# A change to a kernel

A Trainium2 kernel in raw Bass. Each change is traced through the code before it is run; then its result is given, and at the end why.

## The inputs

From the reference program:

~~~python
kernel_name = 'mk_gnn_ffn_d2_gnn_r32_ca5d2a'
~~~

The reference program's inputs, by name, type and shape:

~~~text
x: float32 [3125, 256]
src: int32 [50000]
dst: int32 [50000]
edge_weight: float32 [50000]
L0_gnn_weight: float32 [256, 256]
L0_ffn_router_w: float32 [8, 256]
L0_ffn_w1: float32 [8, 682, 256]
L0_ffn_w2: float32 [8, 256, 682]
L0_ffn_w3: float32 [8, 682, 256]
L1_gnn_W: float32 [256, 256]
L1_gnn_b: float32 [256]
L1_ffn_gamma: float32 [256]
L1_ffn_beta: float32 [256]
L1_ffn_Wr: float32 [256, 8]
L1_ffn_br: float32 [8]
L1_ffn_W1: float32 [8, 256, 512]
L1_ffn_b1: float32 [8, 512]
L1_ffn_W2: float32 [8, 512, 256]
L1_ffn_b2: float32 [8, 256]
~~~

## The kernel

This version passes the check below. Parts that the changes do not touch are left out, as marked.

~~~python
import concourse.bass as bass
from concourse import mybir
from contextlib import ExitStack
FP32 = mybir.dt.float32
FP16 = mybir.dt.float16
BF16 = mybir.dt.bfloat16
I32 = mybir.dt.int32
ALU = mybir.AluOpType
ACT = mybir.ActivationFunctionType
AX = mybir.AxisListType
P = 128
NODES, C = 3125, 256
EDGES = 50000
NT = 26
FULL = NODES // P
REST = NODES - FULL * P
ROWS = NT * P
NB = FULL + 1
EC = 392
ELAST = EDGES - (P - 1) * EC
PADKEY = NT * P
NCH = 416
RANK_AT = 6
GU = 16
HT = NCH // GU
CP = 176
SLOTS = P * NCH
# ... lines 28 to 32 left out
H0C = 6
H0R = H0 - 5 * P
H1 = 512
TT = 56
TP = 4
# ... lines 38 to 45 stand in the diff
CLAMPED = "table() limits the offsets to those of the last tile or expert before they are stored"
class Chain:
    def __init__(self, eng, sem):
        self.eng, self.sem, self.n, self.i, self.per, self.start = eng, sem, 0, None, 0, 0
    def __call__(self, ins, wait=True):
        ins.then_inc(self.sem, 1)
        self.n += 1
        if wait:
            self.sync()
    def at(self):
        if self.i is None:
            return self.n
        return self.i * self.per + (self.start + self.n)
    def sync(self, lag=0):
        self.eng.wait_ge(self.sem, self.at() - lag)
    def loop(self, count, per, body, lo=0, at_block=False):
        if lo == 0:
            body(0)
            lo = 1
        entry = self.n
        with (whole_block if at_block else plain_loop)(self.eng, lo, count) as i:
            self.n, self.i, self.per, self.start = 0, i, per, entry - lo * per
            body(i)
            assert self.n == per, (self.n, per)
            self.i, self.n = None, entry + (count - lo) * per
def after(eng, sem, value):
    if isinstance(value, int) and value <= 0:
        return
    eng.wait_ge(sem, value)
def whole_block(eng, lo, count):
    return eng.bass.Fori(lo, count, engines=bass.OrderedEngineSet([eng.engine]), head_slot={eng.engine: 0})
def turns(eng, count, body, peel=1, at_block=False):
    for i in range(peel):
        body(i)
    with (whole_block if at_block else plain_loop)(eng, peel, count) as i:
        body(i)
def plain_loop(eng, lo, count):
    return eng.Fori(lo, count)
def gnn_moe_program(nc, x_in, src, dst, edge_weight, w_gnn0, router0, w1_0, w2_0, w3_0,
                    w_gnn1, b_gnn1, gamma, beta, wr1, br1, w1_1, b1_1, w2_1, b2_1, out):
    ctx = ExitStack()
    with ctx:
        def sb(name, shape, dt=FP32):
            return ctx.enter_context(nc.sbuf_tensor(name, shape, dt))
        def sem(name):
            return ctx.enter_context(nc.semaphore(name))
# ... lines 92 to 96 left out
        xn_t = dram("xn_t", (ROWS, C))
        sorted_t = [dram("sorted0_t", (SLOTS, 3)), dram("sorted1_t", (SLOTS + NCH, 2))]
        kept_t = dram("kept_t", (P, 4 * EC))
        y_t = [dram("y0_t", (TT * P, C)), dram("y1_t", (TT * P, C))]
        tables = [support_t, u1_t, u2_t]
        X = sb("X", [P, NT * C])
        A = sb("A", [P, NT * C])
        W = sb("W", [P, 34112])
        S = sb("S", [P, 6 * C])
        iota_f = sb("iota_f", [P, P])
        ident = sb("ident", [P, P])
        below = sb("below", [P, P])
        ones = sb("ones", [P, P])
        iota_h = sb("iota_h", [P, NCH], FP16)
        pcol = sb("pcol", [P, 1])
        low_s = [sb("low0", [P, NCH]), sb("low1", [P, NCH])]
        idx_s = [sb("idx0", [P, NCH], I32), sb("idx1", [P, NCH], I32)]
        wgt_s = sb("wgt_s", [P, NCH])
        goff_sb = sb("goff_sb", [33, NCH + 2], I32)
        goff = [goff_sb[0:1, :], goff_sb[32:33, :]]
        dinv = sb("dinv", [P, NT])
        dinv2 = sb("dinv2", [P, NT])
        mv = sb("mv", [P, NT, 2])
# ... lines 120 to 127 stand in the diff
        def slots(area, at):
            return area[:, at:at + TP * C].rearrange("p (s c) -> p s c", s=TP)
        ot = slots(S, 0)
        exp_out = slots(S, 0)
        def earr(k):
            return X[:, k * EC:(k + 1) * EC]
        key_f, low_f, oth_f, wh_f, wm_f, wl_f, lane_f, chunk_f, pos_f, t1_f, t2_f = [earr(k) for k in range(11)]
        key_i, oth_i, t1_i, t2_i = [earr(k).bitcast(I32) for k in range(11, 15)]
        w_f = earr(15)
        assert 16 * EC <= NT * C
        words0 = X[:, 11 * EC:11 * EC + 3 * CP].rearrange("p (t w) -> p t w", w=3)
        back0 = X[:, 0:3 * NCH].rearrange("p (t w) -> p t w", w=3)
        behind0 = X[0:NB, 6 * EC:6 * EC + NCH]
        K0 = GU * C + 4 * P
        kept = X[:, K0:K0 + 4 * EC]
        words1 = kept[:, 0:2 * EC].rearrange("p (t w) -> p t w", w=2)
        place1 = kept[:, 2 * EC:3 * EC].bitcast(I32)
        key1 = kept[:, 3 * EC:4 * EC]
        ta1, tb1, pos1 = [S[:, k * EC:(k + 1) * EC] for k in range(3)]
        behind1 = S[0:NB, 0:NCH]
        oc = A[:, 0:SU * NCH // 2].bitcast(BF16).rearrange("p (s n) -> p s n", s=SU)
        LO = SU * NCH // 2
# ... lines 150 to 154 left out
        ZW = NCH // 4
# ... lines 156 to 164 left out
        rwT = sb("rwT", [P, 2, E8])
# ... lines 166 to 183 left out
        rows1 = wslice(GU * C)
        oh1 = wslice(4 * P)
        rows0 = X[:, 0:GU * C]
        oh0 = X[:, GU * C:GU * C + 4 * P]
        hop_rows = [r.rearrange("p (g c) -> p g c", g=GU) for r in (rows0, rows1, rows1)]
# ... lines 189 to 194 left out
        inv_tile = [S[:, INV + k * NB * TT // 2:INV + (k + 1) * NB * TT // 2].bitcast(FP16).rearrange("p (t n) -> p t n", t=NB)
                    for k in range(2)]
        xs = A[:, 0:2 * C].rearrange("p (s c) -> p s c", s=2)
# ... lines 198 to 202 left out
        yg = A[:, 0:2 * TP * C].rearrange("p (s k c) -> p s k c", s=TP, k=2)
        keptA = A[:, 3412:3412 + 4 * EC]
        words1A = keptA[:, 0:2 * EC].rearrange("p (t w) -> p t w", w=2)
        place1A = keptA[:, 2 * EC:3 * EC].bitcast(I32)
        key1A = keptA[:, 3 * EC:4 * EC]
        back1 = A[:, 5000:5000 + 2 * NCH].rearrange("p (t w) -> p t w", w=2)
# ... lines 209 to 223 left out
        gate = sb("gate", [P, 2, NT])
        gath_i = sb("gath_i", [P, 2, NT], I32)
        token_of = sb("token_of", [P, TT], I32)
        eoff = sb("eoff", [1, TT], I32)
# ... lines 228 to 231 left out
        i1 = small[:, 128:154].bitcast(I32)
        i2 = small[:, 160:186].bitcast(I32)
        est = S[0:1, 0:TT]
        ecount = S[0:1, TT:2 * TT]
        const_ready = sem("const_ready")
        dve_step = sem("dve_step")
        act_step = sem("act_step")
        pool_step = sem("pool_step")
        x_half_loaded = [sem(f"x_half{h}_loaded") for h in range(2)]
        wg0_loaded = sem("wg0_loaded")
        edges_loaded = [sem("edges0_loaded"), sem("edges1_loaded")]
        sorted_zeroed = sem("sorted_zeroed")
        ranked = [sem("ranked0"), sem("ranked1")]
        placed = [[sem(f"placed{k}_{h}") for h in range(2)] for k in range(2)]
        placed_back = [sem("placed0_back"), sem("placed1_back")]
        kept_stored = sem("kept_stored")
        relu_added = sem("relu_added")
        xn_stored = [[sem(f"xn{m}_stored{h}") for h in range(2)] for m in range(2)]
        token_onehots = sem("token_onehots")
        token_mm = sem("token_mm")
        token_ready = sem("token_ready")
# ... lines 253 to 261 left out
        small_mm_out = sem("small_mm_out")
        x_reloaded = sem("x_reloaded")
        hops_added = [sem(f"hop{h}_added") for h in range(3)]
        hops_mm = [sem(f"hop{h}_mm") for h in range(3)]
# ... lines 266 to 272 stand in the diff
        sort_weighted = sem("sort_weighted")
        sort_mm = sem("sort_mm")
        sort_ready = [sem(f"sort{k}_ready") for k in range(2)]
        proj = [{n: sem(f"proj{k}_{n}") for n in ("xn", "tr", "xt", "mm", "ev")} for k in range(4)]
# ... lines 277 to 282 left out
        ffn = [{n: sem(f"ffn{m}_{n}") for n in ("tx", "fT", "h", "act", "hh", "th", "hT", "y", "ys", "bias")} for m in range(2)]
        xs_loaded = [[sem(f"xs{m}_loaded{s}") for s in range(2)] for m in range(2)]
        ys_stored = [[sem(f"ys{m}_stored{s}") for s in range(2)] for m in range(2)]
        y_gathered = [[sem(f"y{m}_gathered{s}") for s in range(TP)] for m in range(2)]
        comb_used = [sem(f"comb{m}_used") for m in range(2)]
# ... lines 288 to 290 left out
        def tile(ap3, t):
            if isinstance(t, int):
                return ap3[:, t, :]
            return ap3[:, bass.ds(t, 1), :].rearrange("p a c -> p (a c)")
        def col(ap2, t):
            return ap2[:, bass.ds(t, 1)] if not isinstance(t, int) else ap2[:, t:t + 1]
        def stores_of(h):
            return 16 * (FT + (1 if h < TR // 2 else 0))
        ON_DVE, ON_PE = (mybir.EngineType.DVE,), (mybir.EngineType.PE,)
        def in_registers(engine, row, lo, n, most):
            part = row[0:1, lo:lo + n] if isinstance(lo, int) else row[0:1, bass.ds(lo, n)]
            _, regs = nc.values_load_multi_w_load_instructions(part, engines=engine, min_val=0, max_val=most,
                                                              skip_runtime_bounds_check_because=CLAMPED)
            return regs
        def load_edges(eng, arr, vec, done):
            eng.dma_start(arr[0:P - 1, :], vec[0:(P - 1) * EC].rearrange("(p t) -> p t", t=EC)).then_inc(done, 16)
            eng.dma_start(arr[P - 1:P, 0:ELAST], vec[(P - 1) * EC:EDGES].rearrange("(p t) -> p t", p=1)).then_inc(done, 16)
        @block.sync
        def _(sp):
            def load_x(to):
                sp.dma_start(to[:, 0:NI, :], x_in[0:NI * P, :].rearrange("(t p) c -> p t c", p=P)).then_inc(x_half_loaded[0], 16)
# ... lines 312 to 319 left out
            for k in range(2):
                w = 3 - k
                sp.dma_start(sorted_t[k][0:SLOTS, :].rearrange("(p n) w -> p (n w)", p=P).rearrange("p (n m) -> p n m", m=ZW),
                             zero.rearrange("p (a m) -> p a m", a=1).to_broadcast([P, 4 * w, ZW])
                             ).then_inc(sorted_zeroed, 16)
            def store_tiles(table, from_slots, ready, done):
                rows = table.rearrange("(t p) c -> p t c", p=P)
                def turn(i, halves=2):
                    for h in range(halves):
                        q = TP * i + 2 * h
                        sp.wait_ge(ready, q + 2)
                        sp.nop(nofuse=True)
                        sp.dma_start(rows[:, q:q + 2, :] if isinstance(q, int) else rows[:, bass.ds(q, 2), :],
                                     from_slots[:, 2 * h:2 * h + 2, :]).then_inc(done[h], 16)
                turns(sp, FT, turn)
# ... lines 335 to 341 stand in the diff
            load_edges(sp, place1, dst, edges_loaded[1])
            load_edges(sp, ta1.bitcast(I32), src, edges_loaded[1])
            sp.wait_ge(ranked[1], 1)
            sp.dma_start(kept_t, kept).then_inc(kept_stored, 16)
            sp.wait_ge(kept_stored, 16)
            sp.wait_ge(hops_added[0], NCH)
# ... lines 348 to 351 left out
            def mixture(m):
                yr = y_t[m].rearrange("(t p) c -> t p c", p=P)
                def store(q, s):
                    sp.wait_ge(ffn[m]["ys"], q + 1)
                    sp.nop(nofuse=True)
                    row = yr[q, :, :] if isinstance(q, int) else yr[bass.ds(q, 1), :, :].rearrange("t p c -> (t p) c")
                    sp.dma_start(row, ys[:, s, :]).then_inc(ys_stored[m][s], 16)
                with sp.Fori(0, TT // 2) as i:
                    for s in range(2):
                        store(2 * i + s, s)
# ... lines 362 to 368 stand in the diff
            sp.dma_start(bg, b_gnn1.rearrange("(a n) -> a n", a=1).to_broadcast([P, C])).then_inc(gnn1_loaded, 16)
            for k in range(2):
                sp.dma_start(gamT[:, k:k + 1], gamma[k * P:(k + 1) * P].rearrange("(p a) -> p a", a=1)).then_inc(gnn1_loaded, 16)
                sp.dma_start(betT[:, k:k + 1], beta[k * P:(k + 1) * P].rearrange("(p a) -> p a", a=1)).then_inc(gnn1_loaded, 16)
            sp.dma_start(wr_s, wr1.rearrange("(k p) e -> p k e", p=P)).then_inc(gnn1_loaded, 16)
            sp.dma_start(br_s, br1.rearrange("(a n) -> a n", a=1).to_broadcast([P, E8])).then_inc(gnn1_loaded, 16)
            for h in (1, 2):
                for half in range(2):
                    sp.wait_ge(hop_start[h], half + 1)
                    sp.dma_start(tables[h].rearrange("(t p) c -> p t c", p=P)[:, half * NI:(half + 1) * NI, :],
                                 a3[:, half * NI:(half + 1) * NI, :]).then_inc(hop_table[h], 16)
                if h == 1:
                    W1v = W1b.rearrange("p (e k n) -> p e k n", e=E8, k=2)
                    W2v = W2b.rearrange("p (e k n) -> p e k n", e=E8, k=4)
                    for e in range(E8):
                        sp.wait_ge(hops_mm[1], (e + 1) * (NCH // (E8 + 2)))
# ... lines 385 to 388 left out
            store_tiles(xn_t, xn[3], proj[3]["xn"], xn_stored[1])
            mixture(1)
            assert FT * TP == FULL
            for i in range(FT):
                sp.wait_ge(comb_used[1], TP * (i + 1))
                sp.dma_start(out[TP * i * P:TP * (i + 1) * P, :].rearrange("(t p) c -> p t c", p=P),
                             x3[:, TP * i:TP * (i + 1), :]).then_inc(out_done, 16)
            sp.wait_ge(comb_used[1], NT)
            sp.dma_start(out[FULL * P:NODES, :], x3[0:REST, FULL, :]).then_inc(out_done, 16)
            sp.wait_ge(out_done, 16 * (FT + 1))
            sp.wait_ge(sorted_zeroed, 32)
            for s in range(2):
                sp.wait_ge(support_out[s], stores_of(s))
                for m in range(2):
                    sp.wait_ge(ys_stored[m][s], 16 * TT // 2)
                    sp.wait_ge(xn_stored[m][s], stores_of(s))
            for h in (1, 2):
                sp.wait_ge(hop_table[h], 32)
        @block.gpsimd
        def _(pool):
# ... lines 409 to 498 stand in the diff
            pool.wait_ge(hop_table[1], 32)
            hop(1)
            pool.wait_ge(hop_table[2], 32)
            hop(2)
# ... lines 503 to 505 left out
        def _(pe):
            def project(k, rhs, n):
                sm = proj[k]
                def product(q, s):
                    pe.wait_ge(sm["xt"], q + 1)
                    after(pe, sm["ev"], q - (TP - 1))
# ... lines 512 to 515 left out
                def turn(i, tiles=TP):
                    for s in range(tiles):
                        q = TP * i + s
                        pe.wait_ge(sm["xn"], q + 1)
                        after(pe, sm["xt"], q - (TP - 1))
                        for b in range(2):
                            last = nc.tensor.transpose(ps[:, s, b * P:(b + 1) * P], xn[k][:, s, b * P:(b + 1) * P], ident[:, :])
                        last.then_inc(sm["tr"], 1)
                    if not (isinstance(i, int) and i == 0):
                        for s in range(TP):
                            product(TP * (i - 1) + s, s)
                turns(pe, FT, turn, peel=2)
                turn(FT, TR)
                for s in range(TR):
                    product(TP * FT + s, s)
# ... lines 531 to 534 left out
            def buckets_behind(k, below_t):
                pe.wait_ge(small_mm_in, k)
                nc.tensor.matmul(ps[0:33, 7, 64:64 + NCH], ones[0:NB, 0:33], below_t, start=True, stop=True).then_inc(small_mm_out, 1)
            def invert(m):
                for k in range(2):
                    pe.wait_ge(token_onehots, 2 * m + k + 1)
                    for t in range(NB):
                        last = nc.tensor.matmul(ps[:, 6, 0:TT], inv_lane[k][:, t, :], inv_tile[k][:, t, :],
                                                start=(k == 0 and t == 0), stop=(k == 1 and t == NB - 1), skip_group_check=True)
                    last.then_inc(token_mm, 1)
            def prep(e):
                for w in range(2):
                    pe.wait_ge(raw_loaded[w], e * 32 + 32)
                    for b in range(2):
                        after(pe, raw_copied, e * 12 + 2 * b + (2 if w else -6))
# ... lines 550 to 556 left out
                after(pe, raw_copied, e * 12)
# ... lines 558 to 580 left out
            def sort_columns(i):
                for s in range(SU):
# ... lines 583 to 585 left out
                    start = isinstance(i, int) and s == 0
                    for j in range(5):
                        piece = Lh[:, s, j, :] if j < 2 else Lb[:, s, j - 1, :]
                        last = nc.tensor.matmul(ps[:, j, 0:NCH], piece, oc[:, s, :],
                                                start=start, stop=not start, skip_group_check=True)
                    last.then_inc(sort_mm, 1)
            def hop(h):
                rows, oh = hop_rows[h], hop_oh[h]
                def turn(i):
                    for g in range(GU):
                        q = GU * i + g
                        pe.wait_ge(row_gathered[g], i * 16 + (16 * HT * h + 16))
                        pe.wait_ge(hops_oh[h], q + 1)
                        after(pe, hops_added[h], q - 3)
                        nc.tensor.matmul(ps[:, g % 4, 0:C], oh[:, g % 4, :], rows[:, g, :],
                                         start=True, stop=True).then_inc(hops_mm[h], 1)
                if h == 0:
                    turns(pe, RANK_AT, turn)
# ... lines 604 to 606 left out
                    with pe.Fori(RANK_AT + 1, HT) as i:
                        turn(i)
                else:
                    turns(pe, HT, turn)
            def mixture(m):
                sm = ffn[m]
# ... lines 613 to 615 left out
                def turn_x(q, s, i):
                    pe.wait_ge(xs_loaded[m][s], i * 16 + 16)
                    for b in range(2):
                        last = nc.tensor.transpose(ps[:, 6, b * P:(b + 1) * P], xs[:, s, b * P:(b + 1) * P], ident[:, :])
                    last.then_inc(sm["tx"], 1)
# ... lines 621 to 626 left out
                def up(q, e):
                    pe.wait_ge(sm["fT"], q + 1)
                    if m == 0:
                        for part in range(4):
                            for b in range(2):
                                at = b * 2 * H0 + part * HALF
                                last = nc.tensor.matmul(ps[:, part, 0:HALF], fT[:, b * P:(b + 1) * P],
                                                        W13[:, bass.ds(e * W13N + at, HALF)], start=(b == 0), stop=(b == 1))
# ... lines 635 to 640 left out
                def down(q, e, count=None):
# ... lines 642 to 644 left out
                    if count is not None:
                        pe.wait_ge(counted_onehot, count + 1)
# ... lines 647 to 656 left out
                def turn(i, last=False):
                    for s in range(2):
                        q = 2 * i + s
                        first = isinstance(i, int) and i == 0 and s == 0
                        if not first:
                            turn_h(q - 1)
                        up(q, expert(q))
                        if not (last and s == 1):
                            turn_x(q + 1, 1 - s, i + s)
                        if not first:
                            down(q - 1, expert(q - 1), i if m == 0 and s == 1 else None)
                turn_x(0, 0, 0)
                turns(pe, TT // 2 - 1, turn)
                turn(TT // 2 - 1, last=True)
                turn_h(TT - 1)
                down(TT - 1, expert(TT - 1))
            pe.wait_ge(raw_copied, 12 * E8)
            turns(pe, (EC - CP) // SU, sort_columns)
            hop(0)
# ... lines 676 to 686 left out
            hop(1)
            hop(2)
# ... lines 689 to 697 left out
        def _(act):
            AF = nc.scalar.activation
            def evacuation(q, s, n):
                act.wait_ge(proj[0]["mm"], q + 1)
                after(act, support_out[s // 2], n * 16)
                AF(ot[:, s, :], ps[:, TP + s, 0:C], ACT.Copy).then_inc(proj[0]["ev"], 1)
            def exps(q, s, n):
                act.wait_ge(proj[2]["ev"], q + 1)
                after(act, act_step, q - (TP - 2))
                AF(exp_out[:, s, :], tile(a3, q), ACT.Exp, bias=col(rstd, q), accum_out=col(dinv2, q)).then_inc(act_step, 1)
            def project(k, evacuate=None):
                late = 2 if k == 2 else 1
                sm = proj[k]
                def turn(i, tiles=TP):
                    for s in range(tiles):
                        q = TP * i + s
                        act.wait_ge(sm["tr"], q + 1)
                        after(act, sm["mm"], q - (TP - 1))
                        if k == 3:
                            scale_shift(xT[k][:, s, :], ps[:, s, 0:C]).then_inc(sm["xt"], 1)
                        else:
                            AF(xT[k][:, s, :], ps[:, s, 0:C], ACT.Copy).then_inc(sm["xt"], 1)
                    if evacuate and not (isinstance(i, int) and i < late):
                        for s in range(TP):
                            evacuate(TP * (i - late) + s, s, i - late)
                turns(act, FT, turn, peel=3)
                turn(FT, TR)
                if evacuate:
                    for i in range(FT + 1 - late, FT + 1):
                        for s in range(TP if i < FT else TR):
# ... lines 728 to 736 left out
            def load_raw(part, e):
                if part < 2:
                    t = (w1_0, w3_0)[part]
                    tv = t[e, :, :] if isinstance(e, int) else t[bass.ds(e, 1), :, :].rearrange("a h c -> (a h) c")
                    act.dma_start(raw13[:, part, 0:5, :], tv[0:5 * P, :].rearrange("(j p) c -> p j c", p=P)).then_inc(raw_loaded[part], 16)
                    act.dma_start(raw13[0:H0R, part, 5, :], tv[5 * P:H0, :]).then_inc(raw_loaded[part], 16)
                else:
                    tv = w2_0[e, :, :] if isinstance(e, int) else w2_0[bass.ds(e, 1), :, :].rearrange("a c h -> (a c) h")
                    act.dma_start(raw2, tv.rearrange("(m p) h -> p m h", p=P)).then_inc(raw_loaded[2], 16)
            def prep(e, last=False):
                def next_raw(part):
                    if not last:
                        act.nop(nofuse=True)
                        load_raw(part, e + 1)
                n = 0
                for w in range(2):
                    for b in range(2):
                        for half in range(2):
                            n += 1
                            width = 512 if half == 0 else H0 - 512
                            at = b * 2 * H0 + w * H0 + half * 512
# ... lines 758 to 760 left out
                            AF(W13[:, bass.ds(e * W13N + at, width)] if not isinstance(e, int) else W13[:, e * W13N + at:e * W13N + at + width],
                               ps[:, 2 * b + half, 0:width], ACT.Copy).then_inc(raw_copied, 1)
                for j0, j1, r, bank, at in ((0, 2, P, 4, 0), (2, 4, P, 5, 0), (4, 5, P, 6, 0), (5, 6, H0R, 6, C)):
                    n += at == 0
# ... lines 765 to 768 left out
                    AF(W2[0:r, bass.ds(e * W2N + j0 * C, width)] if not isinstance(e, int) else W2[0:r, e * W2N + j0 * C:e * W2N + j0 * C + width],
                       ps[0:r, bank, at:at + width], ACT.Copy).then_inc(raw_copied, 1)
# ... lines 771 to 779 left out
            AF(rwT[:, :, :].rearrange("p k e -> p (k e)"), ps[:, 4, 0:2 * E8], ACT.Copy).then_inc(act_step, 1)
# ... lines 781 to 783 left out
            def weigh(i):
                for s in range(SU):
                    q = SU * i + s
                    act.wait_ge(sort_onehot_plain, q + 1)
                    after(act, sort_mm, q - SU + 1)
                    for j, part in enumerate((wh_f, wm_f, wl_f)):
# ... lines 790 to 805 stand in the diff
                    act.wait_ge(sm["tx"], q + 1)
                    if m == 1:
                        scale_shift(fT, ps[:, 6, 0:C]).then_inc(sm["fT"], 1)
                    else:
                        AF(fT, ps[:, 6, 0:C], ACT.Copy).then_inc(sm["fT"], 1)
                def transposed_h(q):
                    act.wait_ge(sm["th"], q + 1)
                    if m == 0:
                        AF(hT[:, 0:512], ps[:, 4, :], ACT.Copy)
                        AF(hT[:, 512:640], ps[:, 5, 0:P], ACT.Copy)
                        AF(hT[0:H0R, 640:768], ps[0:H0R, 5, P:2 * P], ACT.Copy).then_inc(sm["hT"], 1)
                    else:
                        AF(hT[:, 0:512], ps[:, 4, :], ACT.Copy).then_inc(sm["hT"], 1)
# ... lines 819 to 826 left out
                def turn(i, last=False):
                    for s in range(2):
                        q = 2 * i + s
                        if not (isinstance(i, int) and i == 0 and s == 0):
                            transposed_h(q - 1)
                        if m == 0:
                            nonlinear(q)
                        if not (last and s == 1):
                            transposed_x(q + 1)
                        if m == 1:
                            nonlinear(q)
                transposed_x(0)
# ... lines 839 to 845 stand in the diff
            AF(ta, tb, ACT.Exp).then_inc(act_to_dve, 1)
            mixture(0)
            act.wait_ge(small_mm_out, 7)
            AF(wgT[:, 0, :], ps[:, 0, 0:C], ACT.Copy)
            AF(wgT[:, 1, :], ps[:, 1, 0:C], ACT.Copy).then_inc(wgT_ready, 1)
# ... lines 851 to 860 stand in the diff
            root(5)
            project(3)
            act.wait_ge(dve_to_act, 6)
            AF(v3, v3, ACT.Exp).then_inc(act_to_dve, 1)
            mixture(1)
        @block.vector
        def _(dve):
            V = nc.vector
            ch = Chain(dve, dve_step)
            loop = ch.loop
            MID_TURN = -(-NI // TP)
            def tile_stats(lo, hi, xv=x3):
                for t in range(lo, hi):
                    ch(V.bn_stats(stats[:, t - lo, :], xv[:, t, :]), wait=False)
                ch.sync()
                for t in range(lo, hi):
                    ch(V.bn_aggr(mv[:, t, :], stats[:, t - lo, :]), wait=False)
                ch.sync()
            def half_stats(half, xv=x3):
                tile_stats(NI * half, NI * (half + 1), xv)
# ... lines 881 to 886 left out
            def mv_mean(t):
                return mv[:, bass.ds(t, 1), 0:1].rearrange("p a b -> p (a b)") if not isinstance(t, int) else mv[:, t, 0:1]
# ... lines 889 to 891 left out
            ch(V.memset(small[:, :], 0.0), wait=False)
# ... lines 893 to 895 left out
            dve.wait_ge(pool_step, 3)
# ... lines 897 to 905 left out
            def running_pair(b):
                pair = [(n, t) for n, t in ((b, (t1_f, t2_f)), (b + 1, (earr(13), earr(14)))) if n < NB]
                lag = len(pair) - 1
                for n, (t, _) in pair:
                    ch(V.tensor_scalar(t, key_f, float(n), None, ALU.is_equal), wait=False)
                for n, (t, u) in pair:
                    ch.sync(lag)
                    ch(V.tensor_tensor_scan(u, t, t, init[:, n:n + 1], ALU.add, ALU.max), wait=False)
                for n, (t, u) in pair:
                    ch.sync(lag)
                    ch(V.tensor_tensor(u, t, u, ALU.mult), wait=False)
                for n, (t, u) in pair:
                    ch.sync(lag if n == b else 0)
                    ch(V.tensor_tensor(pos_f, pos_f, u, ALU.add), wait=False)
                ch.sync()
            def offsets_begin(below_t):
                ch(V.tensor_tensor(padn[0:NB, 0:NB], incl[0:NB, 0:NB], ident[0:NB, 0:NB], ALU.mult))
                ch(V.tensor_reduce(small[0:NB, 188:189], padn[0:NB, 0:NB], AX.X, ALU.add))
                V.tensor_scalar(below_t, iota_h[0:NB, 0:NCH], float(P), small[0:NB, 188:189], ALU.mult, ALU.is_ge).then_inc(small_mm_in, 1)
            def table(starts, count, n, width, ends):
                ch(V.memset(count, 0.0))
                for b in range(n):
                    ch(V.scalar_tensor_tensor(count, starts, incl[0:1, b:b + 1], count, ALU.is_ge, ALU.add))
                ch(V.tensor_scalar(count, count, float(ends), float(width), ALU.min, ALU.mult))
            def split_key(key, low_out, tile_out, low_i, tile_i):
                ch(V.tensor_scalar(tile_i, key, 7, None, ALU.arith_shift_right), wait=False)
                ch(V.tensor_scalar(low_i, key, P - 1, None, ALU.bitwise_and))
                ch(V.tensor_copy(tile_out, tile_i), wait=False)
# ... lines 934 to 939 left out
            def offsets(k, row):
                ch(V.memset(goff[k][:, 0:2], 0), wait=False)
                ch(V.tensor_scalar(goff[k][:, 2:NCH + 2], ps[row:row + 1, 7, 64:64 + NCH], float(NB - 1), float(C), ALU.min, ALU.mult))
            dve.wait_ge(edges_loaded[0], 96)
            split_key(key_i, low_f, key_f, t2_i, t1_i)
            ch(V.tensor_scalar(oth_f, oth_i, -float(MID), None, ALU.add), wait=False)
            for b in range(NB):
                ch(V.tensor_scalar((t1_f, t2_f, pos_f, lane_f)[b % 4], key_f, float(b), None, ALU.is_equal, ALU.add,
                                   accum_out=cnt[:, b:b + 1]), wait=(b % 4 == 3))
            ch.sync()
            V.memset(pos_f, 0.0).then_inc(small_mm_in, 1)
            bf = t1_i.bitcast(BF16)[:, 0:EC]
# ... lines 952 to 956 left out
            for n, part in enumerate((low_f, oth_f, w_f)):
                ch(V.tensor_copy(words0[:, :, n], part[:, 0:CP]), wait=False)
# ... lines 959 to 963 left out
            for half in range(2):
                dve.wait_ge(x_half_loaded[half], 16 + 16 * half)
                half_stats(half, x0)
            inverse_root(1)
            def give(i, tiles=TP):
                for s in range(tiles):
                    q = TP * i + s
                    after(dve, proj[0]["tr"], q - (TP - 1))
                    normalise(q, xn[0][:, s, :], rstd, x0).then_inc(proj[0]["xn"], 1)
            for n in range(NB // 2 + 1):
                if n <= FT:
                    give(n, TP if n < FT else TR)
                running_pair(2 * n)
            ch(V.tensor_scalar(t1_i, pos_f, -1.0, None, ALU.add))
            ch(V.tensor_scalar(t2_i, t1_i, P - 1, None, ALU.bitwise_and), wait=False)
            ch(V.tensor_scalar(t1_i, t1_i, 7, None, ALU.arith_shift_right))
            ch(V.tensor_copy(lane_f, t2_i), wait=False)
            ch(V.tensor_copy(chunk_f, t1_i))
            V.scalar_tensor_tensor(t2_i, lane_f, float(NCH), chunk_f, ALU.mult, ALU.add).then_inc(ranked[0], 1)
            dve.wait_ge(raw_transposed, 11 * E8)
            def sort_columns(i):
                for s in range(SU):
                    q = SU * i + s
                    c = q + CP
                    after(dve, sort_mm, q - SU + 1)
# ... lines 989 to 992 left out
            turns(dve, (EC - CP) // SU, sort_columns)
            dve.wait_ge(sort_mm, EC - CP)
            dve.wait_ge(placed_back[0], 16)
            ch(V.scalar_tensor_tensor(low_s[0][:, :], back0[:, :, 0], -1.0, ps[:, 0, 0:NCH], ALU.add, ALU.add), wait=False)
            ch(V.scalar_tensor_tensor(idx_s[0][:, :], back0[:, :, 1], float(MID), ps[:, 1, 0:NCH], ALU.add, ALU.add), wait=False)
            ch(V.tensor_tensor(wgt_s[:, :], back0[:, :, 2], ps[:, 4, 0:NCH], ALU.add))
            ch(V.tensor_tensor(wgt_s[:, :], wgt_s[:, :], ps[:, 3, 0:NCH], ALU.add))
            V.tensor_tensor(wgt_s[:, :], wgt_s[:, :], ps[:, 2, 0:NCH], ALU.add).then_inc(sort_ready[0], 1)
            dve.wait_ge(sort_ready[0], 1)
# ... lines 1002 to 1004 left out
            def hop(h):
# ... lines 1006 to 1014 left out
                def add(q, g, at):
                    dve.wait_ge(hops_mm[h], q + 1)
# ... lines 1017 to 1021 left out
                def turn(i, beside=()):
                    for g in range(GU):
                        q = GU * i + g
                        if g % 8 == 0:
                            offs = offsets_of(q)
                        onehot(q, g)
                        if not (isinstance(i, int) and i == 0 and g < 2):
                            add(q - 2, (g - 2) % GU, offs[g % 8])
                        if g in beside:
                            beside[g](i)
# ... lines 1032 to 1045 left out
                dve.wait_ge(hops_added[h], NCH)
# ... lines 1047 to 1049 left out
            def second_words(i):
                dve.wait_ge(edges_loaded[1], 64)
                ch(V.tensor_copy(words1[:, :, 1], ta1.bitcast(I32)), wait=False)
                split_key(place1, words1[:, :, 0], key1, tb1.bitcast(I32), pos1.bitcast(I32))
            def second_count(n):
                def count(i):
# ... lines 1056 to 1085 left out
            for half in range(2):
                dve.wait_ge(x_half_loaded[half], 2 * (16 + 16 * half))
                part = slice(half * NI * C, (half + 1) * NI * C)
                V.scalar_tensor_tensor(X[:, part], A[:, part], 0.0, X[:, part], ALU.max, ALU.add).then_inc(relu_added, 1)
                dve.wait_ge(relu_added, half + 1)
# ... lines 1091 to 1093 left out
                def turn(i, tiles=TP):
                    for s in range(tiles):
                        q = TP * i + s
                        after(dve, proj[k]["tr"], q - (TP - 1))
                        if s % 2 == 0:
                            after(dve, xn_stored[m][s // 2], i * 16)
                        normalise(q, xn[k][:, s, :], rstd).then_inc(proj[k]["xn"], 1)
                    if not (isinstance(i, int) and i < 2):
                        take(TP * (i - 2), TP)
# ... lines 1103 to 1137 left out
            def places(m):
# ... lines 1139 to 1148 left out
                ch(V.tensor_scalar(gath_i[:, :, :].rearrange("p k t -> p (k t)"), fpos, -1.0, 0.0, ALU.add, ALU.max), wait=False)
# ... lines 1150 to 1158 left out
                for k in range(2):
# ... lines 1160 to 1162 left out
                    ch(V.tensor_tensor(inv_tile[k], iota_h[:, 0:TT].rearrange("p (a n) -> p a n", a=1).to_broadcast([P, NB, TT]),
                                       spread(tiles, TT), ALU.is_equal), wait=False)
                    ch(V.tensor_tensor(inv_lane[k], iota_h[:, 0:P].rearrange("p (a n) -> p a n", a=1).to_broadcast([P, NB, P]),
                                       spread(lanes, P), ALU.is_equal))
                    V.tensor_tensor(inv_tile[k], inv_tile[k], spread(token[:, 0:NB], TT), ALU.mult).then_inc(token_onehots, 1)
# ... lines 1168 to 1172 left out
                V.tensor_scalar(token_of[:, :], ps[:, 6, 0:TT], float(MID), None, ALU.add).then_inc(token_ready, 1)
            def combine(m):
                def turn(i, tiles=TP):
                    for s in range(tiles):
                        t = TP * i + s
                        dve.wait_ge(y_gathered[m][s], i * 32 + 32)
                        ch(V.scalar_tensor_tensor(tile(x3, t), yg[:, s, 0, :], col(gate[:, 0, :], t), tile(x3, t), ALU.mult, ALU.add))
                        V.scalar_tensor_tensor(tile(x3, t), yg[:, s, 1, :], col(gate[:, 1, :], t), tile(x3, t), ALU.mult, ALU.add).then_inc(comb_used[m], 1)
                if m == 0:
                    loop(MID_TURN, TP, turn)
                    dve.wait_ge(comb_used[m], MID_TURN * TP)
                    half_stats(0)
                    loop(FT, TP, turn, lo=MID_TURN)
                    dve.wait_ge(comb_used[m], FT * TP)
# ... lines 1187 to 1190 left out
                dve.wait_ge(comb_used[m], NT)
# ... lines 1192 to 1206 left out
            def mixture(m):
# ... lines 1208 to 1211 left out
                def hidden(q):
# ... lines 1213 to 1218 left out
                    else:
                        e = in_registers(ON_DVE, eoff, q, 1, E8 - 1)[0]
                        dve.wait_ge(sm["h"], q + 1)
                        V.tensor_tensor(sil[:, 0:H1], ps[:, 0, :], b1b[:, bass.ds(e * H1, H1)], ALU.add).then_inc(sm["bias"], 1)
                def result(q, s, i):
# ... lines 1224 to 1231 left out
                    else:
                        V.tensor_tensor(ys[:, s, :], ps[:, 7, 0:C], b2b[:, bass.ds(e * C, C)], ALU.add).then_inc(sm["ys"], 1)
                def turn(i):
                    if m == 0:
                        after(dve, sm["y"], 2 * i - 1)
                        V.tensor_tensor(low_oh, iota_h[:, 1:P + 1].rearrange("p (a n) -> p a n", a=1).to_broadcast([P, DU, P]),
                                        some(words1A[:, :, 0], i * DU, P), ALU.is_equal)
                        V.tensor_tensor(tile_oh, iota_h[:, 0:NT].rearrange("p (a n) -> p a n", a=1).to_broadcast([P, DU, NT]),
                                        some(key1A, i * DU, NT), ALU.is_equal).then_inc(counted_onehot, 1)
                    for s in range(2):
                        q = 2 * i + s
                        hidden(q)
                        if s == 1:
                            result(q - 1, 0, i)
                        elif not (isinstance(i, int) and i == 0):
                            result(q - 1, 1, i - 1)
# ... lines 1248 to 1253 left out
            ch(V.tensor_scalar(low_s[1][:, :], back1[:, :, 0], -1.0, None, ALU.add), wait=False)
            V.tensor_copy(idx_s[1][:, :], back1[:, :, 1]).then_inc(sort_ready[1], 1)
# ... lines 1256 to 1295 left out
            for half in range(2):
                for t in range(half * NI, (half + 1) * NI):
                    ch(V.scalar_tensor_tensor(tile(x3, t), tile(a3, t), col(rstd, t), tile(x3, t), ALU.add, ALU.add), wait=False)
# ... lines 1299 to 1334 left out
~~~

## The check

Each version is built for the chip and then run in the instruction-level simulator with its race detector on. The run must end, and the outputs must be finite and agree with the reference within bounds. A version can fail by a data race, a semaphore race, a deadlock, NaN or inf, wrong values, a read of memory that it has not written, or a refusal by the build. The simulator fills memory that was never written with NaN and refuses most reads of bytes that still belong to an earlier tile.

## Change 1, to the kernel above

~~~diff
--- before.py
+++ after.py
@@ -38,8 +38,8 @@
 FT = NT // TP
 TR = NT - FT * TP
 FIRST = 3
-PRE = 4
-GP = (EC // (TT // 2) - 2) // 2
+PRE = 112
+GP = (EC - PRE) // TT
 EPS = 1e-5
 BIG = 3.0e38
 HALF = H0 // 2
@@ -120,8 +120,6 @@
         rstd = sb("rstd", [P, NT])
         stats = S[:, 0:NT // 2 * 6].rearrange("p (t n) -> p t n", n=6)
         small = sb("small", [P, 192])
-        istage = sb("istage", [P, 32], I32)
-        pstage = sb("pstage", [P, 2, 14])
         x3 = X[:, :].rearrange("p (t c) -> p t c", c=C)
         a3 = A[:, :].rearrange("p (t c) -> p t c", c=C)
         ps = ctx.enter_context(nc.psum_tensor("ps", [P, 8, 512], FP32))
@@ -266,7 +264,6 @@
         hops_oh = [sem(f"hop{h}_onehot") for h in range(3)]
         row_gathered = [sem(f"row_gathered{g}") for g in range(GU)]
         hop_table = [sem(f"hop{h}_table") for h in range(3)]
-        hop_staged = [sem(f"hop{h}_staged") for h in range(3)]
         hop_start = [sem(f"hop{h}_start") for h in range(3)]
         sort_onehot = sem("sort_onehot")
         sort_onehot_plain = sem("sort_onehot_plain")
@@ -335,7 +332,7 @@
                 turn(FT, TR // 2)
             store_tiles(support_t, ot, proj[0]["ev"], support_out)
             for h in range(2):
-                sp.wait_ge(placed[0][h], 64 * (CP // 8))
+                sp.wait_ge(placed[0][h], 16 * (CP // 2))
             sp.wait_ge(sort_mm, EC - CP)
             sp.dma_start(back0, sorted_t[0].rearrange("(p n) w -> p n w", p=P)).then_inc(placed_back[0], 16)
             sp.wait_ge(edges_cleared, 2)
@@ -362,7 +359,7 @@
             store_tiles(xn_t, xn[1], proj[1]["xn"], xn_stored[0])
             mixture(0)
             for h in range(2):
-                sp.wait_ge(placed[1][h], 64 * (EC // 8))
+                sp.wait_ge(placed[1][h], 16 * (EC // 2))
             sp.dma_start(back1, sorted_t[1][0:SLOTS, :].rearrange("(p n) w -> p n w", p=P)).then_inc(placed_back[1], 16)
             sp.wait_ge(ffn[0]["y"], TT)
             sp.dma_start(wgn, w_gnn1.rearrange("(m p) c -> p m c", p=P)).then_inc(gnn1_loaded, 16)
@@ -409,90 +406,54 @@
             pool.iota(iota_f[:, :], [[1, P]], base=0, channel_multiplier=0, allow_small_or_imprecise_dtypes=True).then_inc(pool_step, 1)
             pool.iota(iota_h[:, :], [[1, NCH]], base=0, channel_multiplier=0, allow_small_or_imprecise_dtypes=True).then_inc(pool_step, 1)
             pool.iota(pcol[:, :], [[0, 1]], base=0, channel_multiplier=1, allow_small_or_imprecise_dtypes=True).then_inc(pool_step, 1)
-            pch = Chain(pool, pool_step)
-            pch.n = 3
-            def stage(*pairs):
-                for dst_ap, src_ap in pairs:
-                    pch(pool.tensor_copy(dst_ap, src_ap), wait=False)
-                pch.sync()
-                pool.nop(nofuse=True)
-            def at(ap, lo, n):
-                return ap[:, lo:lo + n] if isinstance(lo, int) else ap[:, bass.ds(lo, n)]
             def hop(h):
-                rows = hop_rows[h]
-                def turn(i):
-                    for half in range(2):
-                        pool.wait_ge(hop_staged[h], 2 * i + (half + 1))
-                        pool.nop(nofuse=True)
-                        st = istage[:, 8 * half:8 * half + 8]
-                        for g in range(8):
-                            pool.indirect_dma_start(rows[:, 8 * half + g, :], None, tables[h],
-                                                    bass.IndirectOffsetOnAxis(ap=st[:, g:g + 1], axis=0)
-                                                    ).then_inc(row_gathered[8 * half + g], 16)
-                turns(pool, HT, turn)
-            def place(k, places, words, count, n):
-                def turn(i):
-                    for half in range(2):
-                        place_group(k, places, words, i * 2 * n + n * half, half, n, i * (16 * n))
-                pch.loop(count, 4, turn)
-            def place_group(k, places, words, c0, half, n, done_before):
-                w = 3 - k
-                after(pool, placed[k][half], done_before)
-                st = istage[:, 8 * half:8 * half + n]
-                pst = pstage[:, half, 0:n * w].rearrange("p (t w) -> p t w", w=w)
-                stage((st, at(places, c0, n)), (pst, words[:, c0:c0 + n, :] if isinstance(c0, int) else words[:, bass.ds(c0, n), :]))
-                for g in range(n):
-                    pool.indirect_dma_start(sorted_t[k], bass.IndirectOffsetOnAxis(ap=st[:, g:g + 1], axis=0),
-                                            pst[:, g, :], None).then_inc(placed[k][half], 16)
+                rows, edges = hop_rows[h], idx_s[0 if h == 0 else 1]
+                for q in range(NCH):
+                    if q % 4 == 0:
+                        after(pool, hops_mm[h], q + 4 - GU)
+                    pool.indirect_dma_start(rows[:, q % GU, :], None, tables[h],
+                                            bass.IndirectOffsetOnAxis(ap=edges[:, q:q + 1], axis=0)
+                                            ).then_inc(row_gathered[q % GU], 16)
+            def place(k, places, words, lo, hi):
+                for c in range(lo, hi):
+                    if c % 8 == 0:
+                        for h in range(2):
+                            after(pool, placed[k][h], 16 * (c // 2 - 4))
+                    pool.indirect_dma_start(sorted_t[k], bass.IndirectOffsetOnAxis(ap=places[:, c:c + 1], axis=0),
+                                            words[:, c, :], None).then_inc(placed[k][c % 2], 16)
             def mixture_rows(m):
                 pool.wait_ge(token_ready, m + 1)
                 for h in range(2):
                     pool.wait_ge(xn_stored[m][h], stores_of(h))
-                def turn(i):
-                    st = istage[:, 16:18]
-                    for s in range(2):
-                        after(pool, xs_loaded[m][s], i * 16)
-                    stage((st, at(token_of, 2 * i, 2)))
-                    for s in range(2):
-                        if not (isinstance(i, int) and i == 0):
-                            pool.wait_ge(ffn[m]["tx"], 2 * i + (s - 1))
-                            pool.nop(nofuse=True)
-                        pool.indirect_dma_start(xs[:, s, :], None, xn_t,
-                                                bass.IndirectOffsetOnAxis(ap=st[:, s:s + 1], axis=0)
-                                                ).then_inc(xs_loaded[m][s], 16)
-                        if m == 0:
-                            place_group(1, place1A, words1A, i * 2 * GP + (PRE * 2 * (GP + 1) + GP * s), s, GP,
-                                        i * (16 * GP) + 16 * PRE * (GP + 1))
-                pch.loop(TT // 2, 5 if m == 0 else 1, turn)
+                for q in range(TT):
+                    after(pool, ffn[m]["tx"], q - 1)
+                    pool.indirect_dma_start(xs[:, q % 2, :], None, xn_t,
+                                            bass.IndirectOffsetOnAxis(ap=token_of[:, q:q + 1], axis=0)
+                                            ).then_inc(xs_loaded[m][q % 2], 16)
+                    if m == 0:
+                        place(1, place1A, words1A, PRE + GP * q, PRE + GP * (q + 1))
             def mixture_gather(m):
                 for s in range(2):
                     pool.wait_ge(ys_stored[m][s], 16 * TT // 2)
-                def turn(i, halves=2):
-                    for h in range(halves):
-                        t = TP * i + 2 * h
-                        after(pool, comb_used[m], t - 2)
-                        st = istage[:, 20 + 4 * h:24 + 4 * h].rearrange("p (k s) -> p k s", k=2)
-                        stage((st, gath_i[:, :, t:t + 2] if isinstance(t, int) else gath_i[:, :, bass.ds(t, 2)]))
-                        for s in range(2):
-                            for k in range(2):
-                                pool.indirect_dma_start(yg[:, 2 * h + s, k, :], None, y_t[m],
-                                                        bass.IndirectOffsetOnAxis(ap=st[:, k, s:s + 1], axis=0)
-                                                        ).then_inc(y_gathered[m][2 * h + s], 16)
-                pch.loop(FT, 2, turn)
-                turn(FT, TR // 2)
+                for t in range(NT):
+                    after(pool, comb_used[m], t + 1 - TP)
+                    for k in range(2):
+                        pool.indirect_dma_start(yg[:, t % TP, k, :], None, y_t[m],
+                                                bass.IndirectOffsetOnAxis(ap=gath_i[:, k, t:t + 1], axis=0)
+                                                ).then_inc(y_gathered[m][t % TP], 16)
             pool.wait_ge(edges_cleared, 1)
             load_edges(pool, key_i, src, edges_loaded[0])
             load_edges(pool, oth_i, dst, edges_loaded[0])
             load_edges(pool, w_f, edge_weight, edges_loaded[0])
             pool.wait_ge(sorted_zeroed, 32)
             pool.wait_ge(ranked[0], 1)
-            place(0, t2_i, words0, CP // 8, 4)
+            place(0, t2_i, words0, 0, CP)
             for s in range(2):
                 pool.wait_ge(support_out[s], stores_of(s))
             pool.wait_ge(sort_ready[0], 1)
             hop(0)
             pool.wait_ge(kept_loaded, 16)
-            place(1, place1A, words1A, PRE, GP + 1)
+            place(1, place1A, words1A, 0, PRE)
             mixture_rows(0)
             mixture_gather(0)
             pool.wait_ge(sort_ready[1], 1)
@@ -790,16 +751,6 @@
                         last = AF(Lb[:, s, 1 + j, :], Lb[:, s, 0, :], ACT.Copy, scale=col(part, q + CP))
                     last.then_inc(sort_weighted, 1)
             turns(act, (EC - CP) // SU, weigh)
-            def stage_indices(h):
-                edges = idx_s[0 if h == 0 else 1]
-                act.wait_ge(sort_ready[0 if h == 0 else 1], 1)
-                def turn(i):
-                    for half in range(2):
-                        g0 = i * GU + 8 * half
-                        after(act, hops_mm[h], g0 - 8)
-                        AF(istage[:, 8 * half:8 * half + 8], edges[:, g0:g0 + 8] if isinstance(g0, int) else edges[:, bass.ds(g0, 8)],
-                           ACT.Copy).then_inc(hop_staged[h], 1)
-                turns(act, HT, turn)
             def mixture(m):
                 sm = ffn[m]
                 def transposed_x(q):
@@ -839,7 +790,6 @@
                 turns(act, TT // 2 - 1, turn)
                 turn(TT // 2 - 1, last=True)
                 transposed_h(TT - 1)
-            stage_indices(0)
             root(2)
             project(1)
             act.wait_ge(dve_to_act, 3)
@@ -851,10 +801,6 @@
             act.wait_ge(dve_to_act, 4)
             AF(dinv[:, :], dinv2[:, :], ACT.Sqrt)
             root(4)
-            for h in (1, 2):
-                if h == 2:
-                    act.wait_ge(hops_mm[1], NCH)
-                stage_indices(h)
             project(2, exps)
             act.wait_ge(act_step, 1 + NT)
             AF(dinv2[:, :], dinv2[:, :], ACT.Ln).then_inc(log_sum_ready, 1)
~~~

### Trace

1. The diff in order.
- Constants: `PRE = 112`, `GP = (EC - PRE) // TT`.
- SBUF: `istage` and `pstage` are removed.
- Semaphores: `hop_staged` is removed.
- SP: the waits on `placed[0][h]` and `placed[1][h]` become `16 * (CP // 2)` and `16 * (EC // 2)`.
- Pool: the `pch` chain, `stage`, `at` and `place_group` go. `hop`, `place`, `mixture_rows` and `mixture_gather` are unrolled and take offsets and words straight from `idx_s`, `t2_i`, `words0`, `place1A`, `words1A`, `token_of` and `gath_i`.
- Act: `stage_indices` and its three calls go, with the wait `hops_mm[1], NCH`.

2. Column coverage. GP = (392 - 112) // 56 = 5. `place(1, ..., 0, PRE)` issues c = 0..111. Row q = 0 issues 112..116, and q = 55 issues 387..391. Together they cover 0..391 once each. `place(0, ..., 0, CP)` issues 0..175.

3. SP totals. Parity splits 176 columns into 88 per semaphore, or 1408, and the wait is 16 * 88 = 1408. For k = 1, 392 gives 196 each, 3136, and the wait is 3136. These are full counts, so `back0` and `back1` are read only after every scatter.

4. Hop buffers. Slot q % 16 is written by gather q. At q = 16 the wait is `hops_mm[h]` >= 4, so matmuls 0..3 have read slots 0..3, which q = 16..19 refill. At q = 200 it is 188, covering slots last used by 184..187. At q = 412 it is 400, covering 396..399. PE waits `row_gathered[g]` at `i * 16 + (16 * HT * h + 16)`. Each slot has one gather outstanding, because its successor needs the matmul that waited for it. Those counts are unambiguous.

5. Can hop gathers read indices too early without `hop_staged`? `idx_s[0]` is written before the increment of `sort_ready[0]`, and Pool has `pool.wait_ge(sort_ready[0], 1)`. The copy into `idx_s[1]` itself carries `.then_inc(sort_ready[1], 1)`, and Pool waits for that before hops 1 and 2. The dtype is I32 in both, and a `[P, 1]` column is the same kind of offset operand as before.

6. Does the first gather of hop 2 overwrite rows still read by hop 1, both using `rows1`? Pool waits `hop_table[2]` >= 32. SP stores that table only after `hop_start[2]`, whose DVE increment is in left-out lines. The table `a3` is a function of hop 1's sums, and DVE has `dve.wait_ge(hops_added[h], NCH)` in `hop`. PE's last read precedes the last add. Act's removed wait protected `istage`, which no longer exists.

7. Hop 0 writes `X[:, 0:4096]`, over `back0` and the sort arrays. `sort_ready[0]` follows DVE's wait for all `sort_mm` and its reads of `back0`. Act's weighing precedes those matmuls through `sort_weighted`. That region is therefore free.

8. Direct sources. Scatters used to read `pstage`; now they read `words0` at X columns 4312..4839 and offsets in `t2_i` at 5488..5879. SP loads `place1` and `ta1` after both full waits on `placed[0]`, and `oh0` (4096..4607) follows `placed_back[0]`. For k = 1, `keptA` is A columns 3412..4979. `yg` occupies 0..2047, `back1` begins at 5000, and later use of A follows `placed_back[1]`, itself behind the full `placed[1]` counts. Longer DMA reads meet no printed early writer.

9. Expert rows. For q, Pool waits `ffn[m]["tx"]` >= q - 1. At q = 2 that is 1, the transpose of row 0 in slot 0; at q = 30 it is 29, covering row 28; at q = 55 it is 54, covering row 53 in slot 1. The transpose itself waited for `xs_loaded`, so each of those semaphores has one DMA outstanding. No cycle: PE needs row q + 1 in the turn of q, and Pool needs only transpose q - 1 to issue it.

10. Combination gathers. For t = 4 the wait is `comb_used` >= 1, for t = 13 it is 10, for t = 25 it is 22. DVE waits `i * 32 + 32` for both gathers of a slot. `gath_i` and `token_of` are rewritten for m = 1 only after all of m = 0's are consumed.

11. `dve.wait_ge(pool_step, 3)` still finds three iota increments. The removed chain added more, but no printed waiter needs them. SBUF use shrinks.

12. The throttle in `place`: `after(pool, placed[k][h], 16 * (c // 2 - 4))` at c % 8 == 0. At c = 8 the value is 0 and the wait is skipped. At c = 16, eight scatters have been issued on each of `placed[k][0]` and `placed[k][1]`, none necessarily complete, and the wait asks for 64 out of 128 outstanding. At c = 96, 48 are issued and 44 are asked for. At c = 168, 84 are issued and 80 asked for.

13. Can different increments meet that wait? The removed `place_group` waited for `done_before`, the total of everything issued on that half: for example, after one group of four, 64 of 64. The new wait at c = 16 can be met by 64 increments spread over eight scatters. The Trainium skill's DMA page says DMAs in flight sharing one semaphore can satisfy an intermediate value with the later DMA's engine completions, and that one queue does not order completions. No Pool line waits for the full count before the next scatter of that parity.

14. Does wrong data follow? No: sources are not reused at that wait, destinations are distinct slots, and SP's final waits are full. The wait only limits the number in flight. The ambiguity is in the semaphore, not in memory. Whether the detector regards scatters issued on one Pool queue as finishing in order is not settled by a printed line; the other DMA waits traced above are full or per-slot counts.

15. Weighing. Buffers, totals and liveness close. The open item is the partial-count wait first met at c = 16 of `place(0, ...)`, on every schedule. If same-queue increments are taken as ordered, the version should pass; otherwise the first report should be a semaphore race there. The forecast leans narrowly to the latter.

Verdict before the run: it fails with a semaphore race (chance of passing: 45 in 100).

### Result

The version failed with a semaphore race.

~~~text
SemaphoreRace: Pool (I-380) waits for semaphore $112 placed0_0 >= 64, which can be met by Pool (I-333) (incremented it to 16), Pool (I-339) (incremented it to 32), Pool (I-345) (incremented it to 48), Pool (I-351) (incremented it to 64) and also by Pool (I-357) (incremented it to 80), Pool (I-363) (incremented it to 96), Pool (I-369) (incremented it to 112), Pool (I-375) (incremented it to 128): on hardware the wait may pass after either.
~~~

## Trying a fix

Steps 12 and 13 found this: I-380 is the wait at c = 16 for `placed0_0` >= 64, while eight scatters, I-333 to I-375, have raised it to 128. The wait must count every scatter issued on that parity, `16 * (c // 2)`.

~~~diff
--- before.py
+++ after.py
@@ -419,5 +419,5 @@
                     if c % 8 == 0:
                         for h in range(2):
-                            after(pool, placed[k][h], 16 * (c // 2 - 4))
+                            after(pool, placed[k][h], 16 * (c // 2))
                     pool.indirect_dma_start(sorted_t[k], bass.IndirectOffsetOnAxis(ap=places[:, c:c + 1], axis=0),
                                             words[:, c, :], None).then_inc(placed[k][c % 2], 16)
~~~

At c = 8 the wait asks for 64 of 64, at c = 16 for 128 of 128; later scatters are issued only after it, so no uncounted increment can meet it. The same holds for k = 1, where c runs on through `mixture_rows`. SP's totals stay 1408 and 3136, and no cycle is added, since scatters wait on nothing else. The remaining risk is a conflict over directly read sources or in left-out lines that the first report hid. Chance of passing: 83 in 100.

The patched version passed the check.

The run confirms the patch, though not on a chip. The fault is cured with more order than needed: at each c % 8 == 0 from c = 8 on, both parities drain, so no scatter stays in flight across that point, and the lag of four per parity is given up. The removed `place_group` drained one half and let the other stay in flight. "scatters wait on nothing else" is false of issue: those in `mixture_rows` follow waits on `ffn[m]["tx"]`. Once issued they need no later step, so no cycle follows.

## Why change 1 failed

The rule is that of the Trainium skill's DMA page: a DMA's 16 is posted by engines that finish independently, so an intermediate value does not say which scatters have landed. The removed `place_group` waited for `done_before`, everything issued on that half.

On a chip, likely only the checker objects: the wait frees no buffer, and SP still waits for every scatter before reading the table.

The trace in hindsight. Steps 12 and 13 decided the case and hold. The result settles the doubt left open in step 14: scatters on one Pool queue are not taken as completing in order, since nothing orders a later scatter's increments after an earlier one's across engines. The patched version keeps the unrolled hops, expert rows and combination gathers traced in steps 4, 9 and 10, so the check accepts those waits. Steps 6, 8 and 10 rested partly on left-out lines, for `hop_start[2]`, the later use of A and the rewriting of `gath_i` and `token_of`; the patched version does not alter them.

To carry over. When a wait on a DMA semaphore asks for less than the total that may have been issued by then, later DMAs' increments can meet it, even on one queue, unless they are ordered after the increments that the wait counts.
